# Order of the tensor engine's work within each slot of the attention output phase

A Trainium2 kernel in raw Bass, reviewed for correctness before it was run.

## The reference

~~~python
import numpy as np
import jax
import jax.numpy as jnp
def _softmax(x, axis=-1):
    return jax.nn.softmax(x, axis=axis)
def _gelu(x):
    return jax.nn.gelu(x, approximate=True)
def _silu(x):
    return jax.nn.silu(x)
def _sigmoid(x):
    return jax.nn.sigmoid(x)
def _layernorm(x, axis=-1, eps=1e-5):
    m = jnp.mean(x, axis=axis, keepdims=True)
    v = jnp.var(x, axis=axis, keepdims=True)
    return (x - m) / jnp.sqrt(v + eps)
def _scatter_add(tgt, idx, src, axis=0):
    return tgt.at[idx].add(src)
def _segment_sum(src, seg, n):
    return jax.ops.segment_sum(src, seg, n)
kernel_name = 'mk_conv_attn_hybrid_d2_conv_nhwc128_0202dc'
def setup_inputs(seed: int = 0):
    np.random.seed(seed)
    _w = jnp.asarray
    def _rec_inputs():
        import jax
        import jax.numpy as jnp
        _gk = jax.random.key(seed)
        x = 7.22e-05 + 1 * jax.random.normal(jax.random.fold_in(_gk, 1), (16, 64, 64, 128), jnp.float32)
        return x
    x = _rec_inputs()
    def _L0_conv_setup():
        import jax, jax.numpy as jnp
        import numpy as np
        B, D0, D1, F, U = (16, 64, 64, 128, 128)
        key = jax.random.key(seed)
        ks = jax.random.split(key, 11)
        std = 0.05
        x = jax.random.normal(ks[0], (B, D0, D1, F), jnp.float32)
        def gen(k):
            kw, ku = jax.random.split(k)
            w = jax.random.normal(kw, (F, U), jnp.float32) * std
            u = jax.random.normal(ku, (U, U), jnp.float32) * std
            b = jnp.zeros((U,), jnp.float32)
            return (w, u, b)
        wf0, uf0, bf0 = gen(ks[1])
        wf1, uf1, bf1 = gen(ks[2])
        wi, ui, bi = gen(ks[3])
        wo, uo, bo = gen(ks[4])
        wc, uc, bc = gen(ks[5])
        return dict(x=x, wf0=wf0, uf0=uf0, bf0=bf0, wf1=wf1, uf1=uf1, bf1=bf1, wi=wi, ui=ui, bi=bi, wo=wo, uo=uo, bo=bo, wc=wc, uc=uc, bc=bc)
    _L0_conv_all = _L0_conv_setup()
    _L0_conv_in = {k: v for k, v in _L0_conv_all.items() if k in ('wf0', 'uf0', 'bf0', 'wf1', 'uf1', 'bf1', 'wi', 'ui', 'bi', 'wo', 'uo', 'bo', 'wc', 'uc', 'bc', )}
    del _L0_conv_all
    def _L1_attn_setup():
        import jax, jax.numpy as jnp
        import numpy as np
        HEADS = 8
        DIM = 128
        DIM_HEAD = 16
        LANDMARKS = 64
        PINV_ITERS = 6
        KS = 33
        LN_EPS = 1e-05
        def moore_penrose_pinv(x, iters=PINV_ITERS):
            abs_x = jnp.abs(x)
            col = abs_x.sum(axis=-1).max()
            row = abs_x.sum(axis=-2).max()
            z = jnp.swapaxes(x, -1, -2) / (col * row)
            I = jnp.eye(x.shape[-1], dtype=x.dtype)
            for _ in range(iters):
                xz = x @ z
                z = 0.25 * z @ (13.0 * I - xz @ (15.0 * I - xz @ (7.0 * I - xz)))
            return z
        key = jax.random.key(seed)
        ks = jax.random.split(key, 4)
        b, n, d = (8, 8192, DIM)
        x = jax.random.normal(ks[0], (b, n, d), dtype=jnp.float32)
        gamma = jnp.ones((d,), jnp.float32)
        beta = jnp.zeros((d,), jnp.float32)
        w_qkv = jax.random.normal(ks[1], (d, 3 * HEADS * DIM_HEAD), jnp.float32) * d ** (-0.5)
        w_out = jax.random.normal(ks[2], (HEADS * DIM_HEAD, d), jnp.float32) * (HEADS * DIM_HEAD) ** (-0.5)
        b_out = jnp.zeros((d,), jnp.float32)
        conv_w = jax.random.normal(ks[3], (HEADS, 1, KS, 1), jnp.float32) * KS ** (-0.5)
        return {'x': x, 'gamma': gamma, 'beta': beta, 'w_qkv': w_qkv, 'w_out': w_out, 'b_out': b_out, 'conv_w': conv_w}
    _L1_attn_all = _L1_attn_setup()
    _L1_attn_in = {k: v for k, v in _L1_attn_all.items() if k in ('gamma', 'beta', 'w_qkv', 'w_out', 'b_out', 'conv_w', )}
    del _L1_attn_all
    def _L1_ffn_setup():
        import jax, jax.numpy as jnp
        import numpy as np
        BN_EPS = 1e-05
        key = jax.random.key(seed)
        k1, k2, k3 = jax.random.split(key, 3)
        B, T, I, H = (64, 2048, 128, 128)
        x = jax.random.normal(k1, (B, T, I), dtype=jnp.float32)
        W = jax.random.normal(k2, (H, I), dtype=jnp.float32) * (1.0 / np.sqrt(I))
        V = jnp.linalg.qr(jax.random.normal(k3, (H, H), dtype=jnp.float32))[0]
        gamma = jnp.ones((H,), dtype=jnp.float32)
        beta = jnp.zeros((H,), dtype=jnp.float32)
        return {'x': x, 'W': W, 'V': V, 'gamma': gamma, 'beta': beta}
    _L1_ffn_all = _L1_ffn_setup()
    _L1_ffn_in = {k: v for k, v in _L1_ffn_all.items() if k in ('W', 'V', 'gamma', 'beta', )}
    del _L1_ffn_all
    return {
        "x": x,
        "L0_conv_wf0": _L0_conv_in["wf0"],
        "L0_conv_uf0": _L0_conv_in["uf0"],
        "L0_conv_bf0": _L0_conv_in["bf0"],
        "L0_conv_wf1": _L0_conv_in["wf1"],
        "L0_conv_uf1": _L0_conv_in["uf1"],
        "L0_conv_bf1": _L0_conv_in["bf1"],
        "L0_conv_wi": _L0_conv_in["wi"],
        "L0_conv_ui": _L0_conv_in["ui"],
        "L0_conv_bi": _L0_conv_in["bi"],
        "L0_conv_wo": _L0_conv_in["wo"],
        "L0_conv_uo": _L0_conv_in["uo"],
        "L0_conv_bo": _L0_conv_in["bo"],
        "L0_conv_wc": _L0_conv_in["wc"],
        "L0_conv_uc": _L0_conv_in["uc"],
        "L0_conv_bc": _L0_conv_in["bc"],
        "L1_attn_gamma": _L1_attn_in["gamma"],
        "L1_attn_beta": _L1_attn_in["beta"],
        "L1_attn_w_qkv": _L1_attn_in["w_qkv"],
        "L1_attn_w_out": _L1_attn_in["w_out"],
        "L1_attn_b_out": _L1_attn_in["b_out"],
        "L1_attn_conv_w": _L1_attn_in["conv_w"],
        "L1_ffn_W": _L1_ffn_in["W"],
        "L1_ffn_V": _L1_ffn_in["V"],
        "L1_ffn_gamma": _L1_ffn_in["gamma"],
        "L1_ffn_beta": _L1_ffn_in["beta"],
    }
def reference(x, L0_conv_wf0, L0_conv_uf0, L0_conv_bf0, L0_conv_wf1, L0_conv_uf1, L0_conv_bf1, L0_conv_wi, L0_conv_ui, L0_conv_bi, L0_conv_wo, L0_conv_uo, L0_conv_bo, L0_conv_wc, L0_conv_uc, L0_conv_bc, L1_attn_gamma, L1_attn_beta, L1_attn_w_qkv, L1_attn_w_out, L1_attn_b_out, L1_attn_conv_w, L1_ffn_W, L1_ffn_V, L1_ffn_gamma, L1_ffn_beta):
    import jax
    import jax.numpy as jnp
    def _L0_conv_ref(x, wf0, uf0, bf0, wf1, uf1, bf1, wi, ui, bi, wo, uo, bo, wc, uc, bc):
        import jax, jax.numpy as jnp
        import numpy as np
        B, D0, D1, F, U = (16, 64, 64, 128, 128)
        b, d0, d1, _ = x.shape
        u_dim = uf0.shape[0]
        def proj(w, bias):
            return jnp.einsum('bijf,fu->ijbu', x, w) + bias
        xf0, xf1, xi, xo, xc = (proj(wf0, bf0), proj(wf1, bf1), proj(wi, bi), proj(wo, bo), proj(wc, bc))
        def col_step(carry, cols):
            h_l, c_l = carry
            pf0, pf1, pi, po, pc, h_u, c_u = cols
            f0 = jax.nn.sigmoid(pf0 + h_u @ uf0)
            f1 = jax.nn.sigmoid(pf1 + h_l @ uf1)
            hsum = h_u + h_l
            it = jax.nn.sigmoid(pi + hsum @ ui)
            ot = jax.nn.sigmoid(po + hsum @ uo)
            cp = jnp.tanh(pc + hsum @ uc)
            c = f0 * c_u + f1 * c_l + it * cp
            h = ot * jnp.tanh(c)
            return ((h, c), (h, c))
        def row_step(carry, xs):
            h_up, c_up = carry
            rf0, rf1, ri, ro, rc = xs
            init = (jnp.zeros((b, u_dim), x.dtype), jnp.zeros((b, u_dim), x.dtype))
            _, (h_row, c_row) = jax.lax.scan(col_step, init, (rf0, rf1, ri, ro, rc, h_up, c_up))
            return ((h_row, c_row), h_row)
        init = (jnp.zeros((d1, b, u_dim), x.dtype), jnp.zeros((d1, b, u_dim), x.dtype))
        _, h_all = jax.lax.scan(row_step, init, (xf0, xf1, xi, xo, xc))
        return jnp.transpose(h_all, (2, 0, 1, 3))
    def _L1_attn_ref(x, gamma, beta, w_qkv, w_out, b_out, conv_w):
        import jax, jax.numpy as jnp
        import numpy as np
        HEADS = 8
        DIM = 128
        DIM_HEAD = 16
        LANDMARKS = 64
        PINV_ITERS = 6
        KS = 33
        LN_EPS = 1e-05
        def moore_penrose_pinv(x, iters=PINV_ITERS):
            abs_x = jnp.abs(x)
            col = abs_x.sum(axis=-1).max()
            row = abs_x.sum(axis=-2).max()
            z = jnp.swapaxes(x, -1, -2) / (col * row)
            I = jnp.eye(x.shape[-1], dtype=x.dtype)
            for _ in range(iters):
                xz = x @ z
                z = 0.25 * z @ (13.0 * I - xz @ (15.0 * I - xz @ (7.0 * I - xz)))
            return z
        b, n, d = x.shape
        h, m, dh = (HEADS, LANDMARKS, DIM_HEAD)
        mu = x.mean(-1, keepdims=True)
        var = ((x - mu) ** 2).mean(-1, keepdims=True)
        xn = (x - mu) * jax.lax.rsqrt(var + LN_EPS) * gamma + beta
        qkv = xn @ w_qkv
        q, k, v = jnp.split(qkv, 3, axis=-1)
        to_heads = lambda t: t.reshape(b, n, h, dh).transpose(0, 2, 1, 3)
        q, k, v = (to_heads(q), to_heads(k), to_heads(v))
        q = q * dh ** (-0.5)
        l = n // m
        q_l = q.reshape(b, h, m, l, dh).mean(axis=3)
        k_l = k.reshape(b, h, m, l, dh).mean(axis=3)
        sim1 = jnp.einsum('bhid,bhjd->bhij', q, k_l)
        sim2 = jnp.einsum('bhid,bhjd->bhij', q_l, k_l)
        sim3 = jnp.einsum('bhid,bhjd->bhij', q_l, k)
        attn1 = jax.nn.softmax(sim1, axis=-1)
        attn2 = jax.nn.softmax(sim2, axis=-1)
        attn3 = jax.nn.softmax(sim3, axis=-1)
        attn2_inv = moore_penrose_pinv(attn2)
        out = attn1 @ attn2_inv @ (attn3 @ v)
        res = jax.lax.conv_general_dilated(v, conv_w, window_strides=(1, 1), padding=((KS // 2, KS // 2), (0, 0)), dimension_numbers=('NCHW', 'OIHW', 'NCHW'), feature_group_count=h)
        out = out + res
        out = out.transpose(0, 2, 1, 3).reshape(b, n, h * dh)
        out = out @ w_out + b_out
        return x + out
    def _L1_ffn_ref(x, W, V, gamma, beta):
        import jax, jax.numpy as jnp
        import numpy as np
        BN_EPS = 1e-05
        B, T, H = (x.shape[0], x.shape[1], W.shape[0])
        Wx = jnp.einsum('bti,hi->bth', x, W)
        flat = Wx.reshape(B * T, H)
        mean = jnp.mean(flat, axis=0)
        var = jnp.var(flat, axis=0)
        Wx = ((flat - mean) * jax.lax.rsqrt(var + BN_EPS) * gamma + beta).reshape(B, T, H)
        Vt = V.T
        def step(yt, wx_t):
            yt = jax.nn.sigmoid(wx_t + yt @ Vt)
            return (yt, yt)
        y0 = jnp.zeros((B, H), dtype=Wx.dtype)
        _, ys = jax.lax.scan(step, y0, jnp.swapaxes(Wx, 0, 1))
        return jnp.swapaxes(ys, 0, 1)
    def _gn(v, G=32, eps=1e-5):
        B_, H_, W_, C_ = v.shape
        g = v.reshape(B_, H_, W_, G, C_ // G)
        m = jnp.mean(g, axis=(1, 2, 4), keepdims=True)
        s = jnp.var(g, axis=(1, 2, 4), keepdims=True)
        return ((g - m) / jnp.sqrt(s + eps)).reshape(v.shape)
    def _ln_c(v, eps=1e-6):
        m = jnp.mean(v, axis=-1, keepdims=True)
        s = jnp.var(v, axis=-1, keepdims=True)
        return (v - m) / jnp.sqrt(s + eps)
    def _ln_t(v, eps=1e-5):
        m = jnp.mean(v, axis=-1, keepdims=True)
        s = jnp.var(v, axis=-1, keepdims=True)
        return (v - m) / jnp.sqrt(s + eps)
    def _to_tokens(v):
        B_, H_, W_, C_ = v.shape
        return v.reshape(B_, H_ * W_, C_)
    def _from_tokens(t, like):
        return t.reshape(like.shape)
    x = x + _L0_conv_ref(_gn(x), L0_conv_wf0, L0_conv_uf0, L0_conv_bf0, L0_conv_wf1, L0_conv_uf1, L0_conv_bf1, L0_conv_wi, L0_conv_ui, L0_conv_bi, L0_conv_wo, L0_conv_uo, L0_conv_bo, L0_conv_wc, L0_conv_uc, L0_conv_bc)
    t = _to_tokens(x)
    t = t + _L1_attn_ref(_ln_t(t), L1_attn_gamma, L1_attn_beta, L1_attn_w_qkv, L1_attn_w_out, L1_attn_b_out, L1_attn_conv_w)
    t = t + _L1_ffn_ref(_ln_t(t), L1_ffn_W, L1_ffn_V, L1_ffn_gamma, L1_ffn_beta)
    x = _from_tokens(t, x)
    return x
_drawn_inputs = setup_inputs
def setup_inputs(seed=0):
    import zlib
    import numpy as np
    out = dict(_drawn_inputs(seed))
    spreads = {'L0_conv_bf0': (0.0, 0.1),
     'L0_conv_bf1': (0.0, 0.1),
     'L0_conv_bi': (0.0, 0.1),
     'L0_conv_bo': (0.0, 0.1),
     'L0_conv_bc': (0.0, 0.1),
     'L1_attn_gamma': (1.0, 0.2),
     'L1_attn_beta': (0.0, 0.1),
     'L1_attn_b_out': (0.0, 0.1),
     'L1_ffn_gamma': (1.0, 0.6),
     'L1_ffn_beta': (0.0, 0.8)}
    factors = {}
    for name, (base, spread) in spreads.items():
        noise = np.random.default_rng([zlib.crc32(name.encode()), seed]).standard_normal(out[name].shape)
        drawn = base * np.exp(spread * noise) if base else spread * noise
        out[name] = jnp.asarray(drawn.astype(out[name].dtype))
    for name, factor in factors.items():
        out[name] = (out[name] * factor).astype(out[name].dtype)
    return out
~~~

## The kernel before

This version passed the check below.

Parts that the change does not touch are left out, as marked.

~~~python
from contextlib import ExitStack
import concourse.bass as bass
from concourse import mybir
F32 = mybir.dt.float32
BF16 = mybir.dt.bfloat16
ALU = mybir.AluOpType
ACT = mybir.ActivationFunctionType
AX = mybir.AxisListType
P = 128
B = 16
G = 64
C = 128
TOK = G * G
NT = TOK // P
SETS = 2
LANES = B // SETS
CHAINS = 2
LPC = LANES // CHAINS
PERIOD = G + 1
WIN = 8
GRAIN = 4
LEAST_UP, LEAST_DOWN = 24, 16
STEPS = 192
SLOT = G + 1
GN_GROUP = 4
EPS = 1e-5
class Memory:
    def __init__(self, nc, ctx):
        self.nc, self.ctx = nc, ctx
    def sb(self, name, shape, dt=F32):
        return self.ctx.enter_context(self.nc.sbuf_tensor(name, shape, dt))
    def ps(self, name, shape, dt=F32):
        return self.ctx.enter_context(self.nc.psum_tensor(name, shape, dt))
    def sem(self, name):
        return self.ctx.enter_context(self.nc.semaphore(name))
# ... lines 36 to 42 left out
GATES_W = ["wf0", "wf1", "wc", "wi", "wo"]
GATES_U = ["uf0", "uf1", "uc", "ui", "uo"]
GATES_B = ["bf0", "bf1", "bc", "bi", "bo"]
# ... lines 46 to 59 left out
def group_norm_phase(nc, x, skew, S, weights, biases):
    with ExitStack() as ctx:
        m = Memory(nc, ctx)
        TB, DB = 6, SKEW_STORES
        LASTD = (LANES - 1) % DB
        D = {q: m.sb(f"gn_skew{q}", [P, STEPS * G]) for q in sorted(range(DB), key=lambda q: q != LASTD)}
# ... lines 66 to 80 left out
        def taken(name):
            mine.append(nc.alloc_semaphore(name=name))
# ... lines 83 to 93 left out
        VS = 7
        NK = SETS * LANES
        ALONE = PERIOD * G
# ... lines 97 to 223 left out
PAIRS = STEPS // (2 * WIN)
# ... lines 225 to 237 left out
HEADS, DH, LM = 8, 16, 64
SEG = TOK // LM
PAIRS_H = HEADS // 2
GT = 4
NG = NT // GT
LSTM_RUN = (2 * G - 1) * SLOT
RMAX = bass.bass_isa.ReduceOp.max
# ... lines 245 to 263 left out
VROW = HEADS * (DH + 1)
QUAD = 32
BLOCK_ROWS = C // QUAD
WIDTH = [1 + QUAD * (r + 1) for r in range(BLOCK_ROWS)]
FROM = [sum(WIDTH[:r]) for r in range(BLOCK_ROWS)]
MOMENTS = sum(WIDTH)
SKEW_STORES = 3
class Kept:
    PARTS = 4 * BLOCK_ROWS - 2
# ... lines 273 to 289 left out
PIECE = 16 * SLOT
class Lead:
    CONST, SEL, HEAD = 12, 5, 5
# ... lines 293 to 332 left out
JOINT = (0, 1, PAIRS - 2, PAIRS - 1)
SPLIT0, SPLIT1 = 2 * 2 * WIN, (PAIRS - 2) * 2 * WIN
HALF = G // 2
FIRST = WIN // 2
LEAST = 12
def joint_rows(t):
    return (0, t + 1) if t < SPLIT0 else (t - PERIOD * (SETS - 1) - G + 1, G)
def lstm_phase(nc, sems, spent, S, R, A, skew, hidden, x, wqkv, gamma, beta):
    W, U, BI = GATES_W, GATES_U, GATES_B
    w, bias = S.w, S.bias
    with ExitStack() as ctx:
# ... lines 344 to 364 left out
        BEGIN = 3 + 16 * CHAINS
# ... lines 366 to 372 left out
        VC, VJ = 9, 7
# ... lines 374 to 391 left out
        LO, HI = runs()
# ... lines 393 to 684 left out
def landmark_phase(nc, sems, R, A, s_st, s_last, x, hidden, xnt, tokens, vals):
    with ExitStack() as ctx:
# ... lines 687 to 724 left out
        S = [m.ps(f"a_s{g}", [P, 512]) for g in range(PAIRS_H)]
        turn = m.ps("a_turn", [P, GT, P])
        proj = m.ps("a_proj", [P, 512])
        L = m.ps("a_l", [P, 512])
# ... lines 729 to 735 left out
        SET, CONST, SEL, CTX = 12, A.CONST, A.SEL, 3
        QUARTERS = 4
        NL = PAIRS_H * NG
        SLOTS = {2: (0, 6), 3: (6, 12), 4: (12, 18), 5: (18, 23), 6: (23, 28), 7: (28, 32)}
        ROUNDED = {0: range(0, 2), 1: range(2, 3), 2: range(3, 4), 3: range(4, 5), 4: range(5, 7), 5: range(7, 8)}
# ... lines 741 to 870 left out
        def _(pe):
# ... lines 872 to 945 left out
            def scores(i, c, q):
# ... lines 947 to 962 left out
                ms.then_inc(s["s"], 1)
            def weigh(i, c, q):
                wait(pe, "exp", PAIRS_H * nth(i, c))
                if c == 0:
# ... lines 967 to 986 left out
            def slot(p, c, q):
# ... lines 988 to 1006 left out
                if valid(j) and c == 0:
                    weigh(j, e, j % 2)
                if valid(i):
                    turn_normed(i, d)
# ... lines 1011 to 1020 left out
                if valid(j) and c:
                    weigh(j, e, j % 2)
                if last:
                    last_rounded_scores(first + 2, end)
# ... lines 1025 to 1036 left out
            each_period(pe, slot)
            weigh(B - 1, NG - 1, 1)
            context(B - 1)
        @block.scalar
# ... lines 1041 to 1252 left out
PINV_ITERS = 6
NP = B * PAIRS_H
PCH = 8
NQ = NP // 2
QCH = 8
NQC = NQ // QCH
TAPS = 33
EDGE = 32
BAND = P + 2 * EDGE
CONST = 12
# ... lines 1263 to 1298 left out
def pinv_phase(nc, sems, R, E, K, band, xnt, tokens, vals, taps, wqkv, w_out, b_out, ffn_wT):
    with ExitStack() as ctx:
# ... lines 1301 to 1341 left out
        HEAD = [slice(0, LM), slice(LM, 2 * LM)]
        TILES = [(r, side) for side in range(2) for r in range(2)]
        EARLY, LATE = (0, 1), (2, 3)
        FREE = 2
        DONE = {(0, 0): 1, (0, 1): 2, (1, 0): 3, (1, 1): 4, (0, 2): 5, (0, 3): 6, (1, 2): 7, (1, 3): 8}
# ... lines 1347 to 1571 left out
def output_phase(nc, sems, R, E, K, xnt, tokens, vals, recips, scaled):
    with ExitStack() as ctx:
# ... lines 1574 to 1600 left out
        names = """merge conv convc qm qc ql lp max mt neg s1 exp pv denc pvc rec att ct add wo res
                   loss scaled based bn pow u centre moments""".split()
        s = {n: sems.sem("o_" + n) for n in names}
        s.update(E.s)
# ... lines 1605 to 1609 left out
        SETUP = 4
# ... lines 1611 to 1623 left out
        def follows(c, k, last):
            return c + k < NG or not last
        def precedes(c, k, first):
            return c >= k or not first
        def at(b, c):
# ... lines 1629 to 1631 left out
        def _(sp):
# ... lines 1633 to 1661 left out
            def slot(b, c, q, first, last):
                if precedes(c, 4, first):
                    store_scaled(b, c - 4)
                if precedes(c, 3, first) and follows(c, 1, last):
                    wait(sp, "res", nth(b, c - 3))
                    load_base(*at(b, c + 1))
                if precedes(c, 1, first):
                    spread(b, c - 1)
                if c < GT and b + 1 < B:
                    wait(sp, "conv", NG * (b + 1))
                    load_v(b + 1, 1, c)
                if c >= GT and b + 2 < B:
                    wait(sp, "conv", NG * (b + 1) + GT)
                    load_v(b + 2, 0, c - GT)
                if precedes(c, 1, first):
                    broadcast(b, c - 1)
                pack(b, c)
                if follows(c, 6, last):
                    wait(sp, "qm", nth(b, c + 2))
                    load_tokens(*at(b, c + 6))
            wait(sp, "conv", GT)
            for piece in range(GT):
                load_v(1, 0, piece)
            for c in range(4, 6):
                wait(sp, "qm", c - 3)
                load_tokens(0, c)
            each_image(sp, slot)
            spread(B - 1, NG - 1)
            broadcast(B - 1, NG - 1)
            for c in range(NG - 4, NG):
                store_scaled(B - 1, c)
            for q in range(2):
                sp.wait_ge(s_ust[q], 16 * B * NG // 2)
        @block.gpsimd
        def _(pool):
            pool.wait_ge(s["const"], CONST)
            pool.wait_ge(s["mask"], PAIRS_H)
            pool.wait_ge(s["pair"], 1)
            pool.wait_ge(s["keep"], 4)
            pool.wait_ge(s["w"], 64)
            def set_keys(b, q):
                if b:
                    pool.tensor_tensor(kb_lp[q][:, :, :], R.head_mask[:, :, :], R.k_lm[:, b:b + 1, :].broadcast_to([C, HEADS, LM]), ALU.mult
                                       ).then_inc(s["setup"], 1)
                pool.wait_ge(s["setup"], SETUP * b + 1)
            def set_pairs(b, q):
                pool.tensor_tensor(kb[q][:, :, :], pair_mask[:, :, :], R.k_lm[:, b:b + 1, :].broadcast_to([C, 2, LM]), ALU.mult
                                   ).then_inc(s["setup"], 1)
                pool.wait_ge(s["setup"], SETUP * b + 2)
            def set_contexts(b, q, h):
                rows = slice(LM * h, LM * h + LM)
                if b:
                    wait(pool, "based", nth(b - 1, GT + h - 1))
                pool.tensor_tensor(zb[q][rows, :, DH * h:DH * h + DH], R.ctx[rows, b:b + 1, :, :].rearrange("p a g d -> p (a g) d"),
                                   one[rows, :].unsqueeze(2).broadcast_to([LM, PAIRS_H, DH]), ALU.mult).then_inc(s["setup"], 1)
                pool.wait_ge(s["setup"], SETUP * b + 3 + h)
            def mask(b, c):
                wait(pool, "denc", 2 * nth(b, c) - 1)
                wait(pool, "merge", nth(b, c) - 2)
                pool.tensor_tensor(pvs[c % 2][:, :], even[c % 2][:, :], keep[0][:, :].broadcast_to([C, 512]), ALU.mult
                                   ).then_inc(s["pvc"], 1)
            def norm(b, c):
                n = nth(b, c) - 1
                b0, c0 = at(b, c)
                r = K.rstd[:, b0, GT * c0:GT * c0 + GT]
                wait(pool, "bn", n + 1)
                pool.tensor_tensor(vare[:, :], mv[:, :, 1], eps[:, :], ALU.add).then_inc(s["pow"], 1)
                pool.wait_ge(s["pow"], 2 * n + 1)
                pool.tensor_tensor(r, vare[:, :], half[:, :], ALU.pow).then_inc(s["pow"], 1)
                pool.wait_ge(s["pow"], 2 * n + 2)
                wait(pool, "moments", n - 1)
                if n >= 2:
                    pool.wait_ge(s_ust[c % 2], 8 * (n - c % 2))
                pool.tensor_tensor(u[c % 2][:, :, 1:1 + C], t2s[c % 2][:, :, :], r.unsqueeze(2).broadcast_to([P, GT, C]), ALU.mult
                                   ).then_inc(s["u"], 1)
            def base(b, c):
                n = nth(b, c) - 1
                tile = bs[c % 4][:, :, :]
                wait(pool, "scaled", GT * (n + 1))
                pool.tensor_tensor(tile, tile, bout[:, :].unsqueeze(1).broadcast_to([P, GT, C]), ALU.add).then_inc(s["based"], 1)
            def slot(b, c, q, first, last):
                if precedes(c, 1, first):
                    mask(b, c - 1)
                if precedes(c, 3, first):
                    norm(b, c - 3)
                if precedes(c, 1, first):
                    base(b, c - 1)
                if not last:
                    if c == 2:
                        wait(pool, "s1", nth(b, 1))
                        set_keys(b + 1, 1 - q)
                    if c == 3:
                        set_pairs(b + 1, 1 - q)
                    if c in (4, 5):
                        set_contexts(b + 1, 1 - q, c - 4)
            set_keys(0, 0)
            set_pairs(0, 0)
            for h in range(2):
                set_contexts(0, 0, h)
            for k in range(2):
                pool.memset(u[k][:, :, 0:1], 1.0).then_inc(K.ready, 1)
            each_image(pool, slot)
            base(B - 1, NG - 1)
            mask(B - 1, NG - 1)
            norm(B - 1, NG - 3)
            norm(B - 1, NG - 2)
            norm(B - 1, NG - 1)
        @block.tensor
        def _(pe):
            pe.wait_ge(s["w"], 64)
            pe.wait_ge(s["const"], CONST)
            pe.wait_ge(s["mask"], PAIRS_H)
            pe.wait_ge(s["pair"], 2)
            def queries(b, c):
                pe.wait_ge(*loaded(s_xl, *at(b, c)))
                wait(pe, "qc", nth(b, c) - 1)
                nc.tensor.matmul(bank_q[:, :], w[:, :], xnT[c % 4][:, :], start=True, stop=True).then_inc(s["qm"], 1)
            def row_maxima(b, c, r, q):
                if r == 0:
                    wait(pe, "ql", nth(b, c))
                    wait(pe, "setup", SETUP * (b + (c == NG) + 1))
                    wait(pe, "neg", nth(b, c) - 1)
                for k in range(2):
                    for half in range(2):
                        if k == 0:
                            wait(pe, "max", GT * (nth(b, c) - 1) + 2 * r + half - 1)
                        rows, heads = slice(LM * half, LM * half + LM), slice(PAIRS_H * half, PAIRS_H * half + PAIRS_H)
                        token = P * (2 * r + k)
                        ml = nc.tensor.matmul(bank_l[half][:, 2 * P * k:2 * P * k + 2 * P], q_lp[c % 2][rows, token:token + P],
                                              kb_lp[q][rows, heads, :].rearrange("c h l -> c (h l)"), start=True, stop=True)
                        if k == 1:
                            ml.then_inc(s["lp"], 1)
            def turn_maxima(b, c):
                wait(pe, "max", GT * nth(b, c))
                for k in range(GT):
                    mt = nc.tensor.matmul(bank_l[0][:, P * k:P * k + P], m1[:, k, :], E.ident_lp[:, :], start=True, stop=True)
                mt.then_inc(s["mt"], 1)
            def scores(b, c, q):
                wait(pe, "neg", nth(b, c))
                wait(pe, "denc", 2 * (nth(b, c) - 1))
                wait(pe, "qc", min(nth(b, c) + 2, B * NG))
                wait(pe, "convc", min(NG + nth(b, c) - 1, B * NG))
                for g in range(PAIRS_H):
                    rows = slice(QUAD * g, QUAD * g + QUAD)
                    nc.tensor.matmul(bank_s[g][:, :], ind[rows, :, :].rearrange("c a l -> c (a l)"), negm[c % 2][rows, :],
                                     start=True, stop=False)
                for g in range(PAIRS_H):
                    rows = slice(QUAD * g, QUAD * g + QUAD)
                    ms = nc.tensor.matmul(bank_s[g][:, :], kb[q][rows, :, :].rearrange("c a l -> c (a l)"), qT[c % 4][rows, :],
                                          start=False, stop=True)
                ms.then_inc(s["s1"], 1)
            def weigh(b, c, q):
                wait(pe, "exp", PAIRS_H * nth(b, c))
                for h in range(2):
                    rows = slice(LM * h, LM * h + LM)
                    for g in range(PAIRS_H):
                        mp = nc.tensor.matmul(bank_pv[h][QUAD * g:QUAD * g + QUAD, :], zb[q][rows, g, :], p1[g][rows, :],
                                              start=True, stop=True)
                mp.then_inc(s["pv"], 1)
            def convolve(b, c, out):
                half, pair = c // GT, c % GT
                pe.wait_ge(s_v[half], 128 * (b + 1))
                turns = out.rearrange("p (n e) -> p n e", e=2 * DH)
                for a in range(2):
                    h = 2 * pair + a
                    for side in range(2):
                        mm = nc.tensor.matmul(turns[LM * side:LM * side + LM, :, DH * a:DH * a + DH], bands[:, h, :],
                                              v[half][side][:, :, (DH + 1) * h:(DH + 1) * h + DH], start=True, stop=True,
                                              skip_group_check=True)
                mm.then_inc(s["conv"], 1)
            def turn_convolved(b, c, q):
                wait(pe, "res", nth(b, c) - 1)
                for k in range(GT):
                    mt = nc.tensor.transpose(bank_x[:, k, :], res[q][:, GT * (c % NG) + k, :], R.ident[:, :])
                mt.then_inc(s["ct"], 1)
            def project(b, c):
                wait(pe, "add", nth(b, c))
                for k in range(GT):
                    mt = nc.tensor.matmul(bank_x[:, k, :], oT[:, P * k:P * k + P], wo[:, :], start=True, stop=True)
                mt.then_inc(s["wo"], 1)
            def moments(b, c):
                n = nth(b, c)
                wait(pe, "u", n)
                if n == 1:
                    pe.wait_ge(K.ready, K.PARTS + 2)
                    wait(pe, "centre", 2)
                for k in range(GT):
                    for g in range(P // QUAD):
                        r = (g - k) % BLOCK_ROWS
                        mm = nc.tensor.matmul(bank_m[QUAD * g:QUAD * g + QUAD, FROM[r]:FROM[r] + WIDTH[r]],
                                              u[c % 2][:, k, 1 + QUAD * r:1 + QUAD * r + QUAD], u[c % 2][:, k, 0:WIDTH[r]],
                                              start=n == 1 and k == 0, stop=n == B * NG and k == GT - 1, skip_group_check=True)
                mm.then_inc(s["moments"], 1)
            def slot(b, c, q, first, last):
                scores(b, c, q)
                nq = q if c + 1 < NG else 1 - q
                if follows(c, 1, last):
                    row_maxima(b, c + 1, 0, nq)
                if precedes(c, 3, first):
                    project(b, c - 3)
                if follows(c, 1, last):
                    row_maxima(b, c + 1, 1, nq)
                if precedes(c, 4, first):
                    moments(b, c - 4)
                weigh(b, c, q)
                if follows(c, 3, last):
                    queries(b, c + 3)
                if follows(c, 1, last):
                    turn_maxima(b, c + 1)
                if not last:
                    convolve(b + 1, c, bank_conv[:, :])
                if precedes(c, 2, first):
                    turn_convolved(b, c - 2, q if c >= 2 else 1 - q)
            nc.tensor.matmul(bank_m[:, 0:C], E.avg[:, :], fw[:, :], start=True, stop=True).then_inc(s["centre"], 1)
            pe.wait_ge(s_band, 16)
            queries(0, 0)
            for c in range(NG):
                wait(pe, "convc", c - 2)
                convolve(0, c, bank_s[c % 3][:, :])
                if c in (1, 3):
                    queries(0, (c + 1) // 2)
                if c in (GT, GT + 2):
                    row_maxima(0, 0, (c - GT) // 2, 0)
            turn_maxima(0, 0)
            wait(pe, "convc", NG)
            each_image(pe, slot)
            project(B - 1, NG - 3)
            turn_convolved(B - 1, NG - 2, 1)
            moments(B - 1, NG - 4)
            project(B - 1, NG - 2)
            turn_convolved(B - 1, NG - 1, 1)
            moments(B - 1, NG - 3)
            project(B - 1, NG - 1)
            moments(B - 1, NG - 2)
            moments(B - 1, NG - 1)
        @block.scalar
        def _(act):
            def copy_queries(b, c):
                wait(act, "qm", nth(b, c))
                wait(act, "s1", nth(b, c) - 4)
                wait(act, "ql", nth(b, c) - 4)
                nc.scalar.activation(qT[c % 4][:, :], bank_q[:, :], ACT.Copy, scale=DH ** -0.5).then_inc(s["qc"], 1)
            def negate(b, c):
                wait(act, "mt", nth(b, c))
                nc.scalar.activation(negm[c % 2][:, :], bank_l[0][:, :], ACT.Copy, scale=-1.0).then_inc(s["neg"], 1)
            def copy_convolved(b, c, q, bank):
                half, pair = c // GT, c % GT
                wait(act, "conv", NG * b + c + 1)
                nc.scalar.activation(res[q][:, NT // 2 * half:NT // 2 * half + NT // 2, 2 * DH * pair:2 * DH * pair + 2 * DH],
                                     bank.rearrange("p (n e) -> p n e", e=2 * DH), ACT.Copy).then_inc(s["convc"], 1)
            def round_queries(b, c):
                wait(act, "qc", nth(b, c))
                wait(act, "lp", GT * (nth(b, c) - 2))
                nc.scalar.activation(q_lp[c % 2][:, :], qT[c % 4][:, :], ACT.Copy).then_inc(s["ql"], 1)
            def scale_base(b, c, tiles):
                act.wait_ge(*loaded(s_bl, b, c))
                for k in tiles:
                    n = GT * c + k
                    nc.scalar.activation(bs[c % 4][:, k, :], bs[c % 4][:, k, :], ACT.Identity, scale=R.gain[:, b, n:n + 1],
                                         bias=R.loss[:, b, n:n + 1]).then_inc(s["scaled"], 1)
            def copy_weighed(b, c):
                wait(act, "pv", nth(b, c))
                if nth(b, c) > 2:
                    act.wait_ge(s_packed, 32 * (nth(b, c) - 2))
                wait(act, "pvc", nth(b, c) - 2)
                nc.scalar.activation(even[c % 2][:, :], bank_pv[0][:, :], ACT.Copy).then_inc(s["denc"], 1)
                wait(act, "merge", nth(b, c) - 2)
                nc.scalar.activation(odd[c % 2][:, :], bank_pv[1][:, :], ACT.Copy).then_inc(s["denc"], 1)
            def slot(b, c, q, first, last):
                for g in range(PAIRS_H):
                    if g == 0:
                        wait(act, "s1", nth(b, c))
                    nc.scalar.activation(p1[g][:, :], bank_s[g][:, :], ACT.Exp).then_inc(s["exp"], 1)
                scale_base(b, c, range(2))
                if follows(c, 2, last):
                    round_queries(b, c + 2)
                copy_weighed(b, c)
                if follows(c, 3, last):
                    copy_queries(b, c + 3)
                if follows(c, 1, last):
                    negate(b, c + 1)
                if not last:
                    copy_convolved(b + 1, c, 1 - q, bank_conv[:, :])
                scale_base(b, c, range(2, 4))
            act.wait_ge(s["keep"], 4)
            nc.scalar.activation(R.loss[:, :, :], R.loss[:, :, :], ACT.Copy, scale=-1.0).then_inc(s["loss"], 1)
            copy_queries(0, 0)
            for c in range(NG):
                copy_convolved(0, c, 0, bank_s[c % 3][:, :])
                if c in (1, 3):
                    copy_queries(0, (c + 1) // 2)
                if c in (2, 3):
                    round_queries(0, c - 2)
            act.wait_ge(s["loss"], 1)
            negate(0, 0)
            each_image(act, slot)
            wait(act, "moments", B * NG)
            nc.scalar.activation(K.sums[:, :], bank_m[:, 0:MOMENTS], ACT.Copy).then_inc(K.ready, 1)
        @block.vector
        def _(dve):
            dve.wait_ge(s["const"], CONST)
            dve.wait_ge(s["keep"], 4)
            def maxima(b, c, n):
                r, half = n // 2, n % 2
                wait(dve, "lp", GT * (nth(b, c) - 1) + n + 1)
                wait(dve, "mt", nth(b, c) - 1)
                nc.vector.tensor_reduce(m1[:, 2 * r:2 * r + 2, LM * half:LM * half + LM].rearrange("p k (g r) -> p k g r", r=QUAD)[:, :, :, 0:2],
                                        bank_l[half][:, :].rearrange("p (k g a l) -> p k g a l", k=2, g=2, a=2), AX.X, ALU.max
                                        ).then_inc(s["max"], 1)
            def residual(b, c):
                out = t2s[c % 2]
                wait(dve, "pow", 2 * (nth(b, c) - 1) - 1)
                wait(dve, "u", nth(b, c) - 2)
                wait(dve, "wo", nth(b, c))
                wait(dve, "based", nth(b, c))
                nc.vector.tensor_tensor(out[:, :, :], bank_x[:, :, :], bs[c % 4][:, :, :], ALU.add).then_inc(s["res"], 1)
                wait(dve, "res", nth(b, c))
                for k in range(GT):
                    nc.vector.bn_stats(st[:, k, :], out[:, k, :])
                dve.drain()
                for k in range(GT):
                    ms = nc.vector.bn_aggr(mv[:, k, :], st[:, k:k + 1, :])
                ms.then_inc(s["bn"], 1)
            def add_convolved(b, c):
                wait(dve, "att", nth(b, c))
                wait(dve, "ct", nth(b, c))
                wait(dve, "wo", nth(b, c) - 1)
                nc.vector.tensor_tensor(oT[:, :], att[c % 2][:, :], bank_x[:, :, :].rearrange("c k t -> c (k t)"), ALU.add).then_inc(s["add"], 1)
            def reciprocals(b, c):
                dve.wait_ge(s_packed, 32 * nth(b, c))
                if nth(b, c) > 1:
                    dve.wait_ge(s_spread, 32 * (nth(b, c) - 1))
                nc.vector.reciprocal(rec_packed[:, :], den_packed[:, :]).then_inc(s["rec"], 1)
            def merge(b, c):
                wait(dve, "pvc", nth(b, c))
                wait(dve, "add", nth(b, c) - 2)
                nc.vector.scalar_tensor_tensor(out=att[c % 2][:, :], in0=odd[c % 2][:, :], scalar=keep[1][:, 0:1], in1=pvs[c % 2][:, :],
                                               op0=ALU.mult, op1=ALU.add).then_inc(s["merge"], 1)
            def normalise(b, c):
                wait(dve, "merge", nth(b, c))
                dve.wait_ge(s_rden, 16 * nth(b, c))
                nc.vector.tensor_tensor(att[c % 2][:, :], att[c % 2][:, :], rden[c % 2][:, :], ALU.mult).then_inc(s["att"], 1)
            def slot(b, c, q, first, last):
                if follows(c, 1, last):
                    for k in range(GT):
                        maxima(b, c + 1, k)
                if precedes(c, 3, first):
                    residual(b, c - 3)
                if precedes(c, 1, first):
                    reciprocals(b, c - 1)
                if precedes(c, 2, first):
                    normalise(b, c - 2)
                    add_convolved(b, c - 2)
                if precedes(c, 1, first):
                    merge(b, c - 1)
            wait(dve, "centre", 1)
            nc.vector.tensor_tensor(K.fwc[:, :], fw[:, :], bank_m[:, 0:C], ALU.subtract).then_inc(s["centre"], 1)
            for k in range(GT):
                maxima(0, 0, k)
            each_image(dve, slot)
            residual(B - 1, NG - 3)
            reciprocals(B - 1, NG - 1)
            merge(B - 1, NG - 1)
            normalise(B - 1, NG - 2)
            add_convolved(B - 1, NG - 2)
            residual(B - 1, NG - 2)
            normalise(B - 1, NG - 1)
            add_convolved(B - 1, NG - 1)
            residual(B - 1, NG - 1)
RT = P
RC = 32
CHUNKS = RT // RC
BLOCKS = TOK // RT
PIECES = 4
PT = RC // PIECES
FILL = 512
def recurrence_phase(nc, sems, K, scaled, ffn_v_t, gamma, beta, out):
    with ExitStack() as ctx:
        m = Memory(nc, ctx)
        UB = 5
        vT = m.sb("f_vT", [C, C])
        gam = m.sb("f_gamma", [C, 1])
        bet = m.sb("f_beta", [C, 1])
        ident = m.sb("f_ident", [P, P])
        stack = m.sb("f_stack", [P, QUAD])
        full = m.sb("f_full", [C, 1 + C])
        prod = m.sb("f_prod", [C, C])
        mean = m.sb("f_mean", [C, 2])
        square = m.sb("f_square", [C, 1])
        vare = m.sb("f_vare", [C, 1])
        half = m.sb("f_half", [C, 1])
        one = m.sb("f_one", [C, 1])
        warm = m.sb("f_warm", [C, 1])
        rstd = m.sb("f_rstd", [C, 1])
        scale = m.sb("f_scale", [C, 1])
        moved = m.sb("f_moved", [C, 1])
        shift = m.sb("f_shift", [C, 1])
        std = m.sb("f_std", [P, B, NT])
        ub = [m.sb(f"f_u{k}", [P, B, C]) for k in range(UB)]
        zT = [m.sb(f"f_zT{q}", [C, RT, B]) for q in range(2)]
        wxn = [m.sb(f"f_wxn{q}", [C, RT, B]) for q in range(2)]
        y = [m.sb(f"f_y{q}", [C, RT, B]) for q in range(2)]
        sums = [m.sb(f"f_sum{q}", [P, B, C]) for q in range(2)]
        idle = m.sb("f_idle", [C, FILL], BF16)
        acc = [m.ps(f"f_acc{k}", [C, RC, B]) for k in range(2)]
        turned = [m.ps(f"f_turned{k}", [P, 4, C]) for k in range(2)]
        zt = m.ps("f_zt", [C, 4, P])
        wxp = [m.ps(f"f_wxp{k}", [C, RC, B]) for k in range(2)]
        junk = m.ps("f_junk", [C, FILL])
        total, spread, pair = junk[:, 0:1 + C], junk[:, 1 + C:1 + 2 * C], acc[1][:, 0, 0:2]
        s_out = [sems.sem(f"f_out{q}") for q in range(2)]
        s_w = sems.sem("f_weights")
        s_const = sems.sem("f_const")
        s_setup = sems.sem("f_setup")
# ... lines 2076 to 2087 left out
        GR = B // 4
# ... lines 2089 to 2203 left out
        def _(pe):
# ... lines 2205 to 2219 left out
            def turn_scaled(T, q, b):
# ... lines 2221 to 2228 left out
                if b % 4 == 3:
                    mt.then_inc(s_zt, 1)
            def weigh(T, q, k, piece, bank):
                n = CHUNKS * T + k
                if piece == 0:
# ... lines 2234 to 2266 left out
            def opening_filler(k, t):
# ... lines 2268 to 2275 left out
                if t in (9, 11, 13, 15):
                    weigh(1, 1, k - 1, (t - 9) // 2, wxp[(k - 1) % 2])
                    return True
                if k == CHUNKS - 1 and t in (17, 19, 21, 23):
                    weigh(1, 1, k, (t - 17) // 2, wxp[k % 2])
                    return True
                if k == CHUNKS - 1 and t in (25, 27, 29, 31):
# ... lines 2283 to 2285 left out
            def filler(T, q, k, t, last):
# ... lines 2287 to 2289 left out
                if t in (9, 11, 13, 15) and not last:
                    weigh(T + 1, 1 - q, k, (t - 9) // 2, wxp[k % 2])
                    return True
                return False
# ... lines 2294 to 2330 left out
            for k, bank in enumerate((wxp[0], wxp[1], turned[0], turned[1])):
                at_bank = bank if k < 2 else bank[:, :, :].rearrange("c j t -> c (j t)").rearrange("c (t b) -> c t b", b=B)
                for piece in range(PIECES):
                    weigh(0, 0, k, piece, at_bank)
            for piece in range(PIECES):
                lay(0, 0, 0, piece)
# ... lines 2337 to 2356 left out
WEIGHTS = ["wf0", "uf0", "bf0", "wf1", "uf1", "bf1", "wi", "ui", "bi", "wo", "uo", "bo", "wc", "uc", "bc"]
def program(nc, args, out):
    def scratch(name, shape):
        return nc.dram_tensor(name, shape, F32, kind="Internal").ap()
# ... lines 2361 to 2370 left out
    with ExitStack() as ctx:
        sems = Memory(nc, ctx)
        S = Shared(sems)
        spent = group_norm_phase(nc, args["x"], skew, S, lstm, lstm)
        K = Kept(sems, sems)
        with ExitStack() as attention:
            R = Resident(Memory(nc, attention), S)
            with ExitStack() as landmark:
                A = Lead(Memory(nc, landmark), sems)
                s_st, s_last = lstm_phase(nc, sems, spent, S, R, A, skew, hidden, args["x"], attn["w_qkv"], attn["gamma"], attn["beta"])
                for sem in spent[:-SKEW_STORES]:
                    nc.release_semaphore(sem)
                landmark_phase(nc, sems, R, A, s_st, s_last, args["x"], hidden, xnt, tokens, vals)
            E = Early(Memory(nc, attention), sems)
# ... lines 2385 to 2387 left out
def kernel(**inputs):
# ... lines 2389 to 2393 left out
    for name, value in inputs.items():
# ... lines 2395 to 2402 left out
        args[name] = nc.dram_tensor(f"in_{name}", a.shape, mybir.dt.from_np(a.dtype), kind="ExternalInput").ap()
    out = nc.dram_tensor("out", (B, TOK, C), F32, kind="ExternalOutput").ap()
# ... lines 2405 to 2408 left out
~~~

## The change

The change reorders each slot of the PE program in `output_phase`. The query projection for three chunks ahead now runs before the weighing step, so the tensor engine has work to do while ScalarE computes the exponentials. The moment accumulation, which only feeds the later batch statistics, moves to the end of the slot, off the path that ScalarE and VectorE wait on. The arithmetic, the semaphores and every wait inside the helpers stay the same.

~~~diff
--- before.py
+++ after.py
@@ -1860,19 +1860,19 @@
                 if precedes(c, 3, first):
                     project(b, c - 3)
                 if follows(c, 1, last):
                     row_maxima(b, c + 1, 1, nq)
-                if precedes(c, 4, first):
-                    moments(b, c - 4)
-                weigh(b, c, q)
                 if follows(c, 3, last):
                     queries(b, c + 3)
+                weigh(b, c, q)
                 if follows(c, 1, last):
                     turn_maxima(b, c + 1)
                 if not last:
                     convolve(b + 1, c, bank_conv[:, :])
                 if precedes(c, 2, first):
                     turn_convolved(b, c - 2, q if c >= 2 else 1 - q)
+                if precedes(c, 4, first):
+                    moments(b, c - 4)
             nc.tensor.matmul(bank_m[:, 0:C], E.avg[:, :], fw[:, :], start=True, stop=True).then_inc(s["centre"], 1)
             pe.wait_ge(s_band, 16)
             queries(0, 0)
             for c in range(NG):
~~~

## The check

The check is the build for the chip, then a run in the instruction-level simulator with its race detector on. The run must end, and the outputs must be finite and agree with the reference within bounds. The ways it can end:

A. it passes
B. a data race: two accesses to the same memory (SBUF, PSUM or DRAM) that nothing orders, a PSUM bank conflict among them
C. a semaphore race: a wait that different increments can meet, or an increment or clear that is not ordered with a wait and can change what the wait sees
D. deadlock or hang: instructions wait on each other for ever, whether the build finds the cycle, the simulator stops, or the run times out
E. NaN or inf turns up in an output or on the way
F. wrong values: finite, but they differ from the reference by more than the check allows
G. a read of memory that was never written or still holds another tile's data, or an access out of bounds
H. the build refuses the kernel: no space, an operand or instruction that the hardware rules do not allow, or a check of the builder such as low-precision accumulation
I. the chip stops the program with an error

## The review, before the run

Only the order of `queries(b, c + 3)` and `moments(b, c - 4)` on PE changes. Any ordering that came from position in the PE stream has to be checked again.

**Moments at the end of the slot.**
- `norm` for flat index n waits for `moments` ≥ n-1. Pool slot c therefore needs `moments(c-5)`, which now ends PE slot c-1.
- PE slot c-1 needs `add(c-4)`, `exp(c-1)`, `max(c)`, `res(c-4)` and `u(c-5)`. `u(c-5)` is produced in Pool slot c-2, and none of these needs Pool slot c. There is no cycle.
- `u[c % 2]` is still protected by `wait(pool, "moments", n - 1)`, and the matmul still waits on `"u"`.
- The order of the moments calls is kept. The epilogue continues with NG-4 after the loop's last NG-5, so `start=n == 1 and k == 0` is still the first call and the count still reaches B*NG.
- `bank_m` holds a running accumulation, and nothing else moves into it.

**Queries, on the input side.**
- `loaded(s_xl, ...)` for c+3 is issued in SP slot c-3, whose waits concern earlier PE slots.
- `wait(pe, "qc", nth - 1)` is already met, because `scores` waits for `qc` ≥ nth(c)+2.
- Reuse of `xnT` is ordered by SP's wait on `qm`. `qT[c % 4]` is protected on ACT by the `s1` and `ql` waits. These are safe, and ACT's order gives no deadlock.

**Queries, on the output side (`bank_q`).** The declarations are not shown, so the PSUM map has to be counted.
- `bank_s` is four full 512-column banks, `bank_l` two, and `bank_x` one. `bank_m` accumulates 33+65+97+129 = 324 columns throughout. That makes eight, which is all of PSUM.
- `bank_q`, `bank_conv` and the two `bank_pv` each need 512 columns more, so they must share banks.
- The waits in `scores` show where. `denc` ≥ 2*(nth-1) frees `bank_pv`, `qc` ≥ nth+2 frees `bank_q`, and `convc` ≥ NG+nth-1 frees `bank_conv`, all before `bank_s` is written. For its operand alone, `scores(c)` would need only `qc` ≥ nth.
- The prologue agrees. It rotates convolutions through `bank_s[c % 3]` while `queries` runs among them, which leaves `bank_s[3]` as the likely `bank_q`.

With that sharing, slot c runs as follows.
- `scores(c)` fills `bank_s[0..3]` and increments `s1`. ACT then runs four `ACT.Exp` reads of `bank_s[g]`.
- Before the change, `weigh` came ahead of `queries`, and its `wait(pe, "exp", PAIRS_H * nth(b, c))` guaranteed that all four reads had ended.
- Now `queries(c+3)` issues its `start=True` matmul into that bank before the wait. Its own waits are the token load and `qc` nth(c+3)-1, which came from ACT slot c-1.

Could something else on PE imply `exp(c)`?
- `row_maxima(c+1)` waits on `ql(c+1)` and `neg(c)`, both from ACT slot c-1, on `setup`, from Pool, and on `max`, from DVE work that depends on `lp` and `mt(c)`.
- `project(c-3)` waits on `add(c-3)`, from DVE slot c-1. None reaches ACT's exponentials of slot c.

In time the overlap is real. By the Trainium skill page "ScalarE: Activation LUTs", an immediate-operand ACTIVATE takes about 186 + 0.833·512 ≈ 610 ns and back-to-back ones overlap by about 93 ns, so four take about 2.2 µs. PE has only a few matmuls and two or three VectorE maxima to get through first.

The query matmul is thus an unordered write against the Exp read in the same PSUM bank. It can replace the scores of a head pair, and the skill page on PSUM treats such simultaneous access as a bank collision. The race detector should stop the run in the first slot, before values are compared.

`convolve` and `weigh` also write shared banks but remain behind the `exp` wait. Shapes, dtypes and instruction forms are unchanged. The place that deserves least trust is `queries` ahead of `weigh`.

A 4%, B 90%, C 1%, D 1%, E 1%, F 2%, G 0.5%, H 0.4%, I 0.1%.

Forecast: B

## The result

The version failed with a data race.

~~~text
PsumBankConflict: PSUM bank conflict (core 0): PE WRITE(o_bank_s3) and the earlier Activation READ(o_bank_s3) both use PSUM bank 3, partitions 0-31, and nothing orders them: the earlier instruction is Activation instruction #3244 and engine PE is only synchronized with Activation instructions through #3240. Two engines may not access one 2048-byte PSUM bank within the same 32-partition quadrant at the same time, reads included and whether or not their bytes overlap (here partitions 0-127 on Activation and 0-127 on PE): the bank is one single-ported RAM per partition and the hardware does not arbitrate. On trn2 the NEFF runs to completion and NRT reports TRAINIUM_NC_ERROR_TYPE_PSUM_COLLISION (NRT_EXEC_COMPLETED_WITH_ERR, code 1004), a colliding read can return corrupted data and a colliding Activation or DVE write is mostly dropped; measured for every pairing of a PE write, an Activation read or write and a DVE read or write in one block, clean across quadrants and across banks. Order the two with a semaphore wait, or put them on different banks. (neuron-cc's scheduler fences such pairs, in a pass concourse does not run; Tile serializes the accesses to each PSUM bank.)
Prior Instruction I-52697 : ACT Activation out=[dt.float32@o_p13_set:[[512, 128], [1, 512]]] in=[dt.float32@o_bank_s3_set:[[512, 128], [1, 512]], 0, 1, 0] func=ActivationFunctionType.Exp  update:S[o_exp]++1
Current Instruction I-43029 :  PE Matmult wait:S[o_qc]>=3 out=[dt.float32@o_bank_s3_set:[[512, 128], [1, 512]]] in=[dt.float32@o_xnT3_set:[[512, 128], [1, 512]], dt.float32@o_wq_set:[[128, 128], [1, 128]]] start_tensor_calc=True stop_tensor_calc=True tile_size=(128, 128) tile_position=(0, 0)  update:S[o_qm]++1
~~~

## The repair

A later version passed the same check. Against the failing version:

~~~diff
--- before.py
+++ after.py
@@ -1851,33 +1851,33 @@
                         mm = nc.tensor.matmul(bank_m[QUAD * g:QUAD * g + QUAD, FROM[r]:FROM[r] + WIDTH[r]],
                                               u[c % 2][:, k, 1 + QUAD * r:1 + QUAD * r + QUAD], u[c % 2][:, k, 0:WIDTH[r]],
                                               start=n == 1 and k == 0, stop=n == B * NG and k == GT - 1, skip_group_check=True)
                 mm.then_inc(s["moments"], 1)
             def slot(b, c, q, first, last):
                 scores(b, c, q)
                 nq = q if c + 1 < NG else 1 - q
                 if follows(c, 1, last):
                     row_maxima(b, c + 1, 0, nq)
+                if precedes(c, 4, first):
+                    moments(b, c - 4)
                 if precedes(c, 3, first):
                     project(b, c - 3)
                 if follows(c, 1, last):
                     row_maxima(b, c + 1, 1, nq)
+                weigh(b, c, q)
                 if follows(c, 3, last):
                     queries(b, c + 3)
-                weigh(b, c, q)
                 if follows(c, 1, last):
                     turn_maxima(b, c + 1)
                 if not last:
                     convolve(b + 1, c, bank_conv[:, :])
                 if precedes(c, 2, first):
                     turn_convolved(b, c - 2, q if c >= 2 else 1 - q)
-                if precedes(c, 4, first):
-                    moments(b, c - 4)
             nc.tensor.matmul(bank_m[:, 0:C], E.avg[:, :], fw[:, :], start=True, stop=True).then_inc(s["centre"], 1)
             pe.wait_ge(s_band, 16)
             queries(0, 0)
             for c in range(NG):
                 wait(pe, "convc", c - 2)
                 convolve(0, c, bank_s[c % 3][:, :])
                 if c in (1, 3):
                     queries(0, (c + 1) // 2)
                 if c in (GT, GT + 2):
~~~

## Which parts matter

Each of these was run through the same check:

- only the part of the repair at lines 1860 to 1860 (from `if precedes(c, 3, first):`) of the failing version: failed with a data race, as before
- only the part of the repair at lines 1864 to 1866 (from `if follows(c, 3, last):`) of the failing version: passed the check
- only the part of the repair at lines 1873 to 1874 (from `if precedes(c, 4, first):`) of the failing version: failed with a data race, as before

## Why

The fault is that `queries(b, c + 3)` now stands ahead of `weigh(b, c, q)` in the PE `slot`. The tool names the output of the query matmul as `o_bank_s3`. So `bank_q` and `bank_s[3]` are the same PSUM memory, although the lines that declare them are left out.

`scores(b, c, q)` fills all four `bank_s` banks and increments `s1`. ScalarE then reads them one after another with `nc.scalar.activation(p1[g][:, :], bank_s[g][:, :], ACT.Exp)`. Bank 3 is read last.

The first statement in a PE slot that waits for those reads is in `weigh`: `wait(pe, "exp", PAIRS_H * nth(b, c))`. In the order before the change, the query matmul came after that wait on the same engine. No wait inside `queries` itself protects the bank from the exponentials. Its `wait(pe, "qc", nth(b, c) - 1)` says that the previous query result was copied out, which ScalarE does before these exponentials. The protection was a matter of position.

The message can be counted to a trip. The failing matmul waits for `S[o_qc]>=3` and reads `o_xnT3`. With `nth(b, c)` equal to `NG * b + c + 1`, as `wait(act, "conv", NG * b + c + 1)` suggests, `nth - 1 = 3` gives b = 0, c = 3, and `xnT[c % 4]` is then `xnT[3]`. The prologue issues queries for chunks 0, 1 and 2 only, so this is `queries(0, 3)`, called from slot (0, 0).

The earlier access writes `o_p13` with Exp from `o_bank_s3`. It is the g = 3 exponential of that same slot.

At that point PE is tied to ScalarE through `wait(pe, "neg", nth(b, c))` in `scores`. `negate(0, 0)` is the last ScalarE work before its slot (0, 0). `negate` is #3240 and the four exponentials are #3241 to #3244. That matches the message.

Between `scores` and `queries`, `row_maxima(0, 1, ...)` waits on `ql`, `setup`, `neg` and `max`. None of these depends on an exponential of slot 0. `project` does not run in that slot.

In the repair, the part at lines 1864 to 1866 removes the fault. It puts `weigh(b, c, q)` back ahead of `queries`. That part alone passed. It is a cure and not a silencing: PE now waits on the semaphore that the four Exp reads increment before it issues the write to bank 3.

The parts at lines 1860 and 1873 to 1874 together move `moments` to an earlier place; alone, the first adds a second call and the second drops the slot's call. Each alone failed with the same race, and the passing run left `moments` at the end of the slot. Moving `moments` therefore had nothing to do with the fault.

Not settled: whether giving `queries` its own wait on `exp` would serve as well (not run), and whether the values would have come out wrong had the run continued. Neither does any run show what the reordering gains in time.

## On a chip

It can do harm on a chip. The Trainium skill page on PSUM states that a TensorE write overlapping a ScalarE read in one bank and quadrant raises `PSUM_COLLISION` and mostly gives the reader wrong data, and the tool message says that a colliding read can return corrupted data. The code adds that a query matmul finishing before the fourth Exp begins would replace that head pair's scores with query projections, without any collision; that timing was not run.

## The review in hindsight

The review was right in letter, place and first trip. The decisive step was to treat the waits in `scores` as evidence of bank sharing. It noted that "`scores(c)` would need only `qc` ≥ nth" for its operand, while the code waits for nth + 2. Together with the count of eight banks and the prologue's `bank_s[c % 3]`, this pointed to `bank_s[3]`, which the message confirms although the declarations are left out.

It then asked whether any other PE wait implied `exp(c)`, and closed `ql`, `neg`, `max` and `add` one by one. It also cleared the move of `moments`, which the passing partial run bears out.

One looseness: it says PE must get through "two or three VectorE maxima". The wait `GT * (nth(b, c) - 1) + 2 * r + half - 1` reaches GT * (nth - 1) + 2 at r = 1, half = 1, so it is two. The finding does not depend on that, since the detector objects to missing order and not to timing.

## What to carry to other kernels

When instructions are reordered on one engine, list what each moved write relied on from the waits that stood before it, and not only the waits inside its own helper. Where PSUM tensors share a bank, a consumer's wait on another engine may protect a later write by position alone. A wait for more than its own operand needs can be a sign of such sharing. If several things move at once, judge each separately: here one move broke the order and the other was harmless.
